# A change to a kernel

A Trainium2 kernel in raw Bass. Each change is traced through the code before it is run; then its result is given, and at the end why.

## The inputs

From the reference program:

~~~python
kernel_name = 'mk_adaln_d1_jaxref_r4_600426'
_drawn_inputs = setup_inputs
def setup_inputs(seed: int=0):
    np.random.seed(seed)
    _w = jnp.asarray
    def _L0_attn_setup():
        import jax, jax.numpy as jnp
        import numpy as np
        D_MODEL = 256
        N_HEADS = 16
        D_HEAD = 64
        B, S = (8, 256)
        EPS = 1.1920929e-07
        key = jax.random.key(seed)
        k1, k2, k3 = jax.random.split(key, 3)
        x = jax.random.normal(k1, (B, S, D_MODEL), dtype=jnp.float32)
        W_qkv = jax.random.normal(k2, (3 * N_HEADS * D_HEAD, D_MODEL), dtype=jnp.float32) * 0.02
        b_qkv = jnp.zeros((3 * N_HEADS * D_HEAD,), dtype=jnp.float32)
        W_o = jax.random.normal(k3, (D_MODEL, N_HEADS * D_HEAD), dtype=jnp.float32) * 0.02
        b_o = jnp.zeros((D_MODEL,), dtype=jnp.float32)
        return {'x': x, 'W_qkv': W_qkv, 'b_qkv': b_qkv, 'W_o': W_o, 'b_o': b_o}
    _L0_attn_in = _L0_attn_setup()
    def _L0_ffn_setup():
        import jax, jax.numpy as jnp
        import numpy as np
        B, S, D, H, E = (8, 512, 256, 1024, 16)
        key = jax.random.key(seed)
        ks = jax.random.split(key, 4)
        sd = 1.0 / np.sqrt(D).astype(np.float32)
        sh = 1.0 / np.sqrt(H).astype(np.float32)
        return {'x': jax.random.normal(ks[0], (B, S, D), jnp.float32), 'Wg': jax.random.normal(ks[1], (D, E), jnp.float32) * sd, 'bg': jnp.zeros((E,), jnp.float32), 'W1': jax.random.normal(ks[2], (E, D, H), jnp.float32) * sd, 'b1': jnp.zeros((E, H), jnp.float32), 'W2': jax.random.normal(ks[3], (E, H, D), jnp.float32) * sh, 'b2': jnp.zeros((E, D), jnp.float32)}
    _L0_ffn_in = _L0_ffn_setup()
    _L0_c = _w((lambda *s: np.random.randn(*s).astype(np.float32) * 0.05)(4, 256))
    _L0_wmod = _w((lambda *s: np.random.randn(*s).astype(np.float32) * 0.05)(256, 6 * 256) * 256 ** (-0.5))
    _d = {'L0_attn_x': _L0_attn_in['x'], 'L0_attn_W_qkv': _L0_attn_in['W_qkv'], 'L0_attn_b_qkv': _L0_attn_in['b_qkv'], 'L0_attn_W_o': _L0_attn_in['W_o'], 'L0_attn_b_o': _L0_attn_in['b_o'], 'L0_ffn_Wg': _L0_ffn_in['Wg'], 'L0_ffn_bg': _L0_ffn_in['bg'], 'L0_ffn_W1': _L0_ffn_in['W1'], 'L0_ffn_b1': _L0_ffn_in['b1'], 'L0_ffn_W2': _L0_ffn_in['W2'], 'L0_ffn_b2': _L0_ffn_in['b2'], 'L0_c': _L0_c, 'L0_wmod': _L0_wmod}
    _x0 = _d['L0_attn_x']
    _d['L0_attn_x'] = jax.random.normal(jax.random.fold_in(jax.random.key(seed), 1), (4, 1024, 256), dtype=_x0.dtype)
    del _x0
    return _d
def setup_inputs(seed=0):
    import zlib
    import numpy as np
    out = dict(_drawn_inputs(seed))
    spreads = {'L0_attn_b_qkv': (0.0, 0.333),
     'L0_attn_b_o': (0.0, 0.296),
     'L0_ffn_bg': (0.0, 0.501),
     'L0_ffn_b1': (0.0, 0.8),
     'L0_ffn_b2': (0.0, 0.8)}
    factors = {'L0_attn_W_qkv': 4.907}
    for name, (base, spread) in spreads.items():
        noise = np.random.default_rng([zlib.crc32(name.encode()), seed]).standard_normal(out[name].shape)
        drawn = base * np.exp(spread * noise) if base else spread * noise
        out[name] = jnp.asarray(drawn.astype(out[name].dtype))
    for name, factor in factors.items():
        out[name] = (out[name] * factor).astype(out[name].dtype)
    return out
~~~

## The kernel

This version passes the check below. Parts that the changes do not touch are left out, as marked.

~~~python
from contextlib import ExitStack
import concourse.bass as bass
from concourse import mybir
P = 128
B, S, D = 4, 1024, 256
H, DH = 16, 64
PAIRS = H // 2
NG = B * PAIRS
TPB = S // P
NT = B * TPB
NC = D // P
NE, HID = 16, 1024
NM = HID // P
CAP = B * S // NE
HALF = 512
# ... lines 16 to 19 left out
LN_EPS = 1e-5
# ... lines 21 to 40 left out
SA, CA, GA, SB, CB, GB = range(6)
# ... lines 42 to 54 left out
        self.seg, self.b, self.j, self.pp, self.before, self.since = seg, b, j, pp, before, since
# ... lines 56 to 75 left out
EOFF = [sum(S - k * P for k in range(kb)) for kb in range(TPB + 1)]
def piece_use(st, piece):
    kind, half = piece
# ... lines 79 to 97 left out
    for b, j0, j1, halves, parts in SEGS[:k]:
# ... lines 99 to 103 left out
    for k, (b, j0, j1, halves, parts) in enumerate(SEGS):
        before = rises_before(k)
# ... lines 106 to 128 left out
def adaln_block(nc, x_d, wqk_d, wv_d, bv_d, wo_d, bo_d, wg_d, bg_d, w1_d, b1_d, w2_d, b2_d, c_d, wmod_d, out_d):
    keep = ExitStack()
    with keep:
# ... lines 132 to 134 left out
        def sb(name, shape, dt=F32, stack=keep):
# ... lines 136 to 140 left out
            return stack.enter_context(nc.sbuf_tensor(name, shape, dt))
        def sem(name):
            return keep.enter_context(nc.semaphore(name))
        mod_s = dram("mod_s", [B, 6 * D])
        z_s = dram("z_s", [NG, P, S])
# ... lines 146 to 148 left out
        modB = sb("modB", [P, B, 6, D])
# ... lines 150 to 152 left out
        mhalf = sb("mhalf", [P, 1])
# ... lines 154 to 169 left out
        E = sb("E", [P, 2, EOFF[TPB]], stack=att)
        XQ = sb("XQ", [P, 2, 2, S], F32R, stack=att)
        XK = sb("XK", [P, 2, 2, S], F32R, stack=att)
        sb("room_for_experts", [P, 2264], stack=att)
        V = sb("V", [P, TPB, 2, P], stack=att)
# ... lines 175 to 178 left out
        mask = sb("mask", [P, S], stack=att)
        hTh = sb("hTh", [P, 2, NC, S], F32R, stack=att)
        hTl = sb("hTl", [P, 2, NC, S], F32R, stack=att)
# ... lines 182 to 189 left out
        zs = sb("zs", [P, S], stack=att)
# ... lines 191 to 193 left out
        hn = sb("hn", [P, D], stack=att)
# ... lines 195 to 199 left out
        lms = sb("lms", [P, 1], stack=att)
        lrr = sb("lrr", [P, 1], stack=att)
        wmod = E[:, 0, :]
        wmod2 = E[:, 1, :]
# ... lines 204 to 211 stand in the diff
        room = E[:, 0, 2 * S:3 * S]
        wst = room[:, 0:6 * TPB].rearrange("p (t k) -> p t k", t=TPB)
        wmv = room[:, 6 * TPB:8 * TPB].rearrange("p (t k) -> p t k", t=TPB)
        wve, wrs, wss, wms, wrr = (room[:, k * TPB:(k + 1) * TPB] for k in range(8, 13))
        att.close()
        top[0] = place["E"]
# ... lines 218 to 240 left out
        assert top[0] <= place["zs"]
# ... lines 242 to 255 left out
        SC = [keep.enter_context(nc.psum_tensor(f"SC{h}", [P, S], F32)) for h in range(2)]
        Z = keep.enter_context(nc.psum_tensor("Z", [P, S], F32))
        XA = keep.enter_context(nc.psum_tensor("XA", [P, HALF], F32))
        XB = keep.enter_context(nc.psum_tensor("XB", [P, HALF], F32))
# ... lines 260 to 268 left out
        wv_lead = sem("wv_lead")
        wv_split = sem("wv_split")
        xln_in = [sem(f"xln_in{k}") for k in range(2)]
        zx_in = [sem(f"zx_in{k}") for k in range(2)]
# ... lines 273 to 280 stand in the diff
        setup = sem("setup")
        silu_done = sem("silu_done")
        mod_mm = sem("mod_mm")
        mod_rows = sem("mod_rows")
        setup_split = sem("setup_split")
        wo_in = sem("wo_in")
        xw_in = sem("xw_in")
        modb0_in = sem("modb0_in")
        wide = sem("wide")
        wide_ve = sem("wide_ve")
        wide_rs = sem("wide_rs")
# ... lines 292 to 298 left out
        wide_lo = sem("wide_lo")
# ... lines 300 to 337 left out
        def load_expert(eng, e, k):
            eng.dma_start(W1[:, k, :, :], w1_d[e].rearrange("(c p) n -> p c n", p=P)).then_inc(we_in[k], 16)
            eng.dma_start(W2[:, k, :, :], w2_d[e].rearrange("(m p) n -> p m n", p=P)).then_inc(we_in[k], 16)
            eng.dma_start(b1t[:, k, :], b1_d[e]).then_inc(we_in[k], 16)
            eng.dma_start(b2B[:, k, :], b2_d[e].unsqueeze(0).broadcast_to([P, D])).then_inc(we_in[k], 16)
# ... lines 343 to 361 stand in the diff
            sp.dma_start(bgB[:, :], bg_d.broadcast_to([P, NE])).then_inc(const_in, 16)
            sp.wait_ge(blank_set, 2)
            sp.wait_ge(wide_ss, 2)
            sp.dma_start(woT[:, :, :], wo_d).then_inc(wo_in, 16)
            def load_tail(st):
                sp.wait_ge(s["wsplit"], st.of("wsplit", 1))
                sp.wait_ge(wv_split, B * COUPLES + 1)
# ... lines 369 to 375 left out
                sp.dma_start(th[:, 0, D:2 * D], x_d[T0]).then_inc(tail_x, 16)
                sp.dma_start(th[:, 1:TAIL, D:2 * D], x_d[T0 + 1:NT].rearrange("t p d -> p t d")).then_inc(tail_x, 16)
# ... lines 378 to 380 left out
            def step(st):
                g = st.g
                if st.has("post"):
# ... lines 384 to 392 left out
                    sp.dma_start(xp[:, st.pp, :], x_d[t]).then_inc(zx_in[st.pp], 16)
                    if isinstance(st.b, int) and st.b == B:
# ... lines 395 to 403 left out
                if st.has("ln"):
                    sp.wait_ge(s["xn"], st.n("xn"))
                    settle(sp, sp_passed)
                    sp.dma_start(xln[:, st.pp, :], x_d[(st.b + 1) * TPB + st.i]).then_inc(xln_in[st.pp], 16)
# ... lines 408 to 412 left out
                if st.has("proj"):
# ... lines 414 to 416 left out
                    if isinstance(st.b, int) and st.b == 1 and isinstance(st.j, int):
# ... lines 418 to 460 left out
                    settle(sp, sp_passed)
                    load_slots(e, k)
                    load_expert(sp, e, k)
        @block.tensor
# ... lines 465 to 479 stand in the diff
                    for t in range(TPB // 2):
# ... lines 481 to 487 stand in the diff
                used = {"a": 0, "b": 0}
                def aux(which):
                    bank, free, name = (XA, auxa_free, "auxa") if which == "a" else (XB, auxb_free, "auxb")
                    pe.wait_ge(free, st.of(name, used[which]))
                    used[which] += 1
                    return bank
                def project(kind, half):
                    which, use = piece_use(st, (kind, half))
                    bank = aux(which)
                    assert used[which] == use
# ... lines 498 to 503 stand in the diff
                        for c in range(NC):
                            for n, (w, x) in enumerate(terms):
                                last = pe.matmul(bank[:, :], w[:, pp, c * QK + col:c * QK + col + P],
                                                 x[:, st.b % 2, c, half * HALF:(half + 1) * HALF],
                                                 start=(c == 0 and n == 0), stop=(c == NC - 1 and n == 2))
                    else:
                        if half == 0:
                            pe.wait_ge(wv_split, st.b * COUPLES + st.j + 1)
                        for t in range(2):
                            tok = (2 * half + t) * P
                            for c in range(NC):
                                for n, (w, x) in enumerate(((Wvh, hTh), (Wvl, hTh), (Wvh, hTl))):
                                    last = pe.matmul(bank[:, t * CV:(t + 1) * CV], x[:, st.b % 2, c, tok:tok + P],
# ... lines 517 to 519 left out
                def score(kb):
# ... lines 521 to 523 left out
                    spans = [(lo, HALF), (HALF, S)] if lo < HALF else [(lo, S)]
                    for n, (a, z) in enumerate(spans):
                        at = COLUMN[kb] + a - lo
                        for t, (kp, qp) in enumerate(((0, 0), (0, 1), (1, 0))):
                            for h in range(2):
                                rows = slice(DH * h, DH * h + DH)
# ... lines 530 to 533 left out
                def weigh(group):
# ... lines 535 to 540 left out
                    for kb in SETS[group]:
                        lo = kb * P
                        spans = [(lo, HALF), (HALF, S)] if lo < HALF else [(lo, S)]
                        for a, z in spans:
                            for h in range(2):
                                last = pe.matmul(Z[DH * h:DH * h + DH, a:z], vs[:, kb, DH * h:DH * h + DH],
                                                 E[:, h, EOFF[kb] + a - lo:EOFF[kb] + z - lo], start=(kb == 0),
                                                 stop=(kb == (3 if z == HALF else TPB - 1)))
                    last.then_inc(s["pv"], 1)
                def transpose_tile(x, which, ready):
                    bank = aux(which)
                    pe.wait_ge(s[ready], st.of(ready, 1))
                    for c in range(NC):
                        last = pe.transpose(bank[:, c * P:(c + 1) * P], x[:, c * P:(c + 1) * P], ident[:, :])
                    last.then_inc(auxa_full if which == "a" else auxb_full, 1)
                for v, visit in enumerate(VISITS):
# ... lines 557 to 559 left out
                    if st.has("post") and v == 5:
                        bank = aux("b")
# ... lines 562 to 569 left out
                    if st.has("post") and v == 1:
                        if isinstance(st.b, int) and st.b == 1:
                            pe.wait_ge(wo_in, 16)
                        bank = aux("a")
# ... lines 574 to 589 left out
            def project_out(n):
                u0, size = GROUPS[n]
                pe.wait_ge(*((tail_z0, 16) if n == 0 else (tail_z, 32)))
                for u in range(u0, u0 + size):
                    bank = Z[:, 0:D] if u == 0 else SC[(u - 1) // 4][:, (u - 1) % 4 * D:((u - 1) % 4 + 1) * D]
# ... lines 595 to 618 left out
            def ranks(lot):
# ... lines 620 to 625 left out
                pe.matmul(XA[:, 0:(t1 - t0) * NE], tri[:, :], flat, start=True, stop=True)
                pe.matmul(XB[:, 0:(t1 - t0) * NE], ones[:, :], flat, start=True, stop=True).then_inc(prefix_mm, 1)
# ... lines 628 to 641 left out
            xbT = [XA, XB]
            hid = [SC[0][:, 0:HALF], SC[0][:, HALF:S], SC[1][:, 0:HALF], SC[1][:, HALF:S]]
            yps = [Z[:, 0:HALF], Z[:, HALF:S]]
            def hidden(e, j, k):
                pe.wait_ge(we_in[k], 64 * (j + 1))
                pe.wait_ge(bT_done, e + 1)
                for m in range(4):
                    if not isinstance(e, int) or e > 0:
# ... lines 650 to 656 left out
            def transpose_rows(e, j, k):
                if not isinstance(e, int) or e > 1:
# ... lines 659 to 665 left out
            def expert(j, k):
                e = NW * j + k
                if not isinstance(e, int) or e + 1 < NE:
                    hidden(e + 1, j + (k + 1) // NW, (k + 1) % NW)
                if not isinstance(e, int) or e + 2 < NE:
# ... lines 671 to 679 left out
            transpose_rows(0, 0, 0)
            transpose_rows(1, 0, 1)
            hidden(0, 0, 0)
            run_experts(pe, expert)
# ... lines 684 to 690 stand in the diff
                for t in range(half * TPB // 2, (half + 1) * TPB // 2):
                    last = act.activation(xw[:, t, :], hw[:, t, :], ACT.Square, accum_out=wss[:, t:t + 1])
                last.then_inc(wide_ss, 1)
            for half in range(2):
                act.wait_ge(wide_turned, half + 1)
                act.activation(hTh[:, 0, :, half * HALF:(half + 1) * HALF], SC[half][:, :].rearrange("p (c t) -> p c t", c=NC),
                               ACT.Copy).then_inc(wide_hi, 1)
            def step(st):
                pp, ap = st.pp, st.att_par
                def exponentials(kb):
                    lo = kb * P
                    at = COLUMN[kb]
                    for h in range(2):
# ... lines 704 to 706 left out
                        act.activation(E[:, h, EOFF[kb]:EOFF[kb + 1]], SC[h][:, at:at + S - lo], ACT.Exp,
                                       bias=nm[:, h, kb:kb + 1], scale=-1.0,
                                       accum_out=rs[:, kb, h:h + 1]).then_inc(exp_done[h], 1)
                def take(kind, half):
                    which, use = piece_use(st, (kind, half))
                    bank, full, at_ = ((XB, auxb_full, st.of("auxb", use)) if which == "b" else
                                       (XA, auxa_full, st.of("auxa", use)))
                    act.wait_ge(full, at_)
                    if kind == "q" and half == 0:
                        act.wait_ge(s["wsplit"], st.of("wsplit", 1))
                    x, k = (XQ, 0) if kind == "q" else (XK, 1)
                    act.activation(x[:, pp, 0, half * HALF:(half + 1) * HALF], bank[:, :], ACT.Identity,
                                   bias=qkb[:, pp, k:k + 1], scale=-1.0 if k else 1.0).then_inc(s["hi"], 1)
                for v, visit in enumerate(VISITS):
                    if st.has("post") and v == 5:
                        act.wait_ge(auxb_full, st.of("auxb", turn_use(st)))
                        act.activation(h2T[:, :, :], XB[:, 0:D].rearrange("p (c t) -> p c t", c=NC), ACT.Copy).then_inc(auxb_free, 1)
# ... lines 724 to 729 left out
                    for kind, half in PIECES[pp].get(v, ()) if st.has("proj") else ():
                        if kind != "v":
                            take(kind, half)
                    if st.has("late") and v == 0:
                        act.wait_ge(s["pv"], st.of("pv", 1))
                        act.wait_ge(z_out, 16 * (st.g - 1))
                        act.activation(zs[:, :], Z[:, :], ACT.Copy).then_inc(s["zevac"], 1)
                        act.wait_ge(s["zevac"], st.of("zevac", 1))
                        if st.has("att"):
                            act.dma_start(z_s[st.g - 1], zs[:, :]).then_inc(z_out, 16)
                    if st.has("ln") and v == 5:
                        act.wait_ge(auxa_full, st.of("auxa", st.has("post") + 3 * st.has("proj") + 1))
                        act.activation(hTh[:, (st.b + 1) % 2, :, bass.ds(st.i * P, P)],
                                       XA[:, 0:D].rearrange("p (c t) -> p c t", c=NC), ACT.Copy).then_inc(s["hThi"], 1)
            run_steps(act, step)
            def turned(n):
                act.wait_ge(tail_turned, n + 1)
                size = GROUPS[n][1] * NC
                act.activation(tT[:, 0:size, :], Z[:, 0:size * P].rearrange("p (c t) -> p c t", c=size), ACT.Copy).then_inc(tail_tT, 1)
# ... lines 749 to 758 left out
            hid = [SC[0][:, 0:HALF], SC[0][:, HALF:S], SC[1][:, 0:HALF], SC[1][:, HALF:S]]
            xbT = [XA, XB]
# ... lines 761 to 763 left out
            def hidden(e, k):
                if not isinstance(e, int) or e > 1:
# ... lines 766 to 772 left out
            def expert(j, k):
                e = NW * j + k
                if not isinstance(e, int) or e + 1 < NE:
                    hidden(e + 1, (k + 1) % NW)
                if not isinstance(e, int) or e + 2 < NE:
# ... lines 778 to 783 left out
        def _(dve):
            start_counters(dve, [*negmax_done, auxa_free, y_done])
            start_counters(dve, [s[n] for n in ("vscaled", "rowinv", "xn", "lnve", "ms", "hn", "pve", "xn2", "dlink")])
            dve.wait_ge(c_exp, 1)
            dve.tensor_scalar(ec[:, :], ec[:, :], 1.0, None, ALU.add).then_inc(setup, 1)
            dve.wait_ge(setup, 1)
            dve.reciprocal(sc[:, :], ec[:, :]).then_inc(setup, 1)
# ... lines 791 to 836 stand in the diff
            for half in range(2):
                dve.wait_ge(wide_rr, half + 1)
                for t in range(half * TPB // 2, (half + 1) * TPB // 2):
                    last = dve.tensor_scalar(hw[:, t, :], hw[:, t, :], wrr[:, t:t + 1], None, ALU.mult)
                last.then_inc(wide_hn, 1)
            for half in range(2):
                cols = slice(half * HALF, (half + 1) * HALF)
                dve.wait_ge(wide_hi, half + 1)
                dve.tensor_tensor(hTl[:, 0, :, cols], SC[half][:, :].rearrange("p (c t) -> p c t", c=NC),
                                  hTh[:, 0, :, cols].bitcast(F32), ALU.subtract).then_inc(wide_lo, 1)
            dve.wait_ge(consts, 5)
            dve.wait_ge(const_in, 64)
            def step(st):
                pp, ap = st.pp, st.att_par
                links = [0]
                def link(ins):
                    links[0] += 1
                    ins.then_inc(s["dlink"], 1)
                    dve.wait_ge(s["dlink"], st.of("dlink", links[0]))
                def stats(x, stt, mv, ve):
                    link(dve.bn_stats(stt[:, :], x))
                    settle(dve, dve_passed)
                    link(dve.bn_aggr(mv[:, :], stt[:, :]))
                    return dve.tensor_scalar(ve[:, :], mv[:, 1:2], LN_EPS, None, ALU.add)
                def scale_values(group):
# ... lines 862 to 873 left out
                    dve.tensor_tensor(vs[:, k0:k1, :].rearrange("p k (h d) -> p k h d", h=2),
                                      V[:, k0:k1, ap, :].rearrange("p k (h d) -> p k h d", h=2),
                                      ri[:, k0:k1, :].unsqueeze(3).broadcast_to([P, k1 - k0, 2, DH]), ALU.mult).then_inc(s["vscaled"], 1)
                def take_values(piece):
                    which, use = piece_use(st, piece)
                    bank, free, full, name = (XB, auxb_free, auxb_full, "auxb") if which == "b" else (XA, auxa_free, auxa_full, "auxa")
                    half = piece[1]
                    dve.wait_ge(full, st.of(name, use))
                    dve.tensor_tensor(V[:, 2 * half:2 * half + 2, :, :].rearrange("p t a d -> p t (a d)"),
                                      bank[:, :].rearrange("p (t d) -> p t d", t=2),
                                      bvB[:, bass.ds(st.j * CV, CV)].unsqueeze(1).broadcast_to([P, 2, CV]), ALU.add).then_inc(free, 1)
                def reduce(kb, heads=(0, 1)):
                    lo = kb * P
                    at = COLUMN[kb]
                    for h in heads:
                        dve.wait_ge(scores_done[h], st.of("scores", kb + 1))
                        settle(dve, dve_passed)
                        dve.tensor_tensor_reduce(SC[h][:, at:at + S - lo], SC[h][:, at:at + S - lo], mask[:, 0:S - lo],
                                                 1.0, BIG, ALU.add, ALU.min, nm[:, h, kb:kb + 1]).then_inc(negmax_done[h], 1)
                def take_low(kind, half):
                    which, use = piece_use(st, (kind, half))
                    cols = slice(half * HALF, (half + 1) * HALF)
                    bank, free = (XB, auxb_free) if which == "b" else (XA, auxa_free)
                    order = [p for k in sorted(PIECES[pp]) for p in PIECES[pp][k] if p[0] != "v"]
                    dve.wait_ge(s["hi"], st.of("hi", order.index((kind, half)) + 1))
                    if kind == "q":
                        last = dve.scalar_tensor_tensor(XQ[:, pp, 1, cols], bank[:, :], qkb[:, pp, 0:1],
                                                        XQ[:, pp, 0, cols].bitcast(F32), ALU.add, ALU.subtract)
                    else:
                        last = dve.scalar_tensor_tensor(XK[:, pp, 1, cols], bank[:, :], qkb[:, pp, 1:2],
                                                        XK[:, pp, 0, cols].bitcast(F32), ALU.subtract, ALU.subtract,
# ... lines 905 to 916 left out
                if ln:
                    dve.wait_ge(s["rstd"], st.of("rstd", 1))
                    dve.wait_ge(s["h"], st.n("h"))
                    dve.tensor_scalar(xnb[:, :], xln[:, pp, :], lmv[:, 0:1], lrs[:, :], ALU.subtract,
                                      ALU.mult).then_inc(s["xn"], 1)
                if post:
                    dve.wait_ge(auxa_full, st.of("auxa", 1))
                    dve.wait_ge(s["x1"], st.n("x1"))
                    dve.tensor_tensor(pt[:, :], XA[:, 0:D], boB[:, :], ALU.add).then_inc(auxa_free, 1)
# ... lines 926 to 932 left out
                if post:
                    dve.wait_ge(s["prstd"], st.of("prstd", 1))
                    dve.wait_ge(s["h2"], st.n("h2"))
                    dve.tensor_scalar(xn2[:, :], x1[:, pp, :], pmv[:, 0:1], prs[:, :], ALU.subtract,
                                      ALU.mult).then_inc(s["xn2"], 1)
# ... lines 938 to 942 left out
                if ln:
                    dve.wait_ge(s["ss"], st.of("ss", 1))
                    dve.tensor_scalar(lms[:, :], lss[:, :], 1.0 / D, RMS_EPS, ALU.mult, ALU.add).then_inc(s["ms"], 1)
# ... lines 946 to 949 left out
                if ln:
                    dve.wait_ge(s["rr"], st.of("rr", 1))
                    dve.wait_ge(auxa_full, st.n("auxa"))
                    dve.tensor_scalar(hn[:, :], ha[:, :], lrr[:, :], None, ALU.mult).then_inc(s["hn"], 1)
# ... lines 954 to 970 left out
                if ln:
                    dve.wait_ge(s["hThi"], st.of("hThi", 1))
                    cols = bass.ds(st.i * P, P)
                    dve.tensor_tensor(hTl[:, (st.b + 1) % 2, :, cols], XA[:, 0:D].rearrange("p (c t) -> p c t", c=NC),
                                      hTh[:, (st.b + 1) % 2, :, cols].bitcast(F32), ALU.subtract).then_inc(auxa_free, 1)
# ... lines 976 to 982 left out
            def norm_tail(n):
                u0, size = GROUPS[n]
                tiles = slice(u0, u0 + size)
# ... lines 986 to 989 left out
                bank = Z[:, 0:D] if u0 == 0 else SC[(u0 - 1) // 4][:, (u0 - 1) % 4 * D:((u0 - 1) % 4 + size) * D]
# ... lines 991 to 999 left out
                dve.tensor_scalar(tve[:, 0:size], tmv[:, 0:size, 1], LN_EPS, None, ALU.add).then_inc(tail_ve, 1)
# ... lines 1001 to 1005 left out
                dve.tensor_tensor(h2_, h2_, each(modB[:, b, SB, :]), ALU.add).then_inc(tail_h2, 1)
            def tail_logits(n):
# ... lines 1008 to 1010 left out
                dve.tensor_tensor(logits[:, T0 + u0:T0 + u0 + size, :],
                                  Z[:, at:at + size * NE].rearrange("p (q e) -> p q e", q=size),
                                  bgB[:, :].unsqueeze(1).broadcast_to([P, size, NE]), ALU.add).then_inc(tail_logged, 1)
            def route_lot(lot):
                t0, t1 = LOTS[lot]
                tiles, count = slice(t0, t1), t1 - t0
                def wide(a):
# ... lines 1018 to 1022 left out
                dve.tensor_tensor(ra_, logits[:, tiles, :], wide(r1), ALU.subtract).then_inc(route_exp0, 1)
# ... lines 1024 to 1027 left out
                dve.tensor_tensor(oh_, rc_, wide(r2), ALU.is_equal).then_inc(onehot, 1)
# ... lines 1029 to 1082 left out
            def expert(j, k):
# ... lines 1084 to 1087 left out
                for b in range(B):
                    for i in range(2):
                        col = xb[:, k, i, GATE + b:GATE + b + 1]
                        if b == 0:
                            if not isinstance(e, int) or e > 0:
                                dve.wait_ge(fin, FIN * e)
                            last = dve.tensor_scalar(grow[:, i, :], modB[:, b, GB, :], col, None, ALU.mult)
                        else:
                            dve.wait_ge(fin, FIN * e + 2 * (b - 1) + i + 1)
                            last = dve.scalar_tensor_tensor(grow[:, i, :], modB[:, b, GB, :], col, grow[:, i, :],
                                                            ALU.mult, ALU.add)
                        last.then_inc(fin, 1)
                dve.wait_ge(y_mm, e + 1 + ONE)
                if not isinstance(e, int) or e > 1:
                    dve.wait_ge(out_done[k % 2], 32 * (NW // 2 * j + k // 2))
                rows = yb[:, k % 2, :, :]
                dve.tensor_tensor(rows, Z[:, (k % 2) * HALF:(k % 2 + 1) * HALF].rearrange("p (i d) -> p i d", i=2),
                                  b2B[:, k, :].unsqueeze(1).broadcast_to([P, 2, D]), ALU.add).then_inc(fin, 1)
                dve.wait_ge(fin, FIN * e + 2 * B + 1)
                dve.tensor_tensor(rows, rows, grow[:, :, :], ALU.mult).then_inc(fin, 1)
                dve.wait_ge(fin, FIN * e + 2 * B + 2)
                dve.tensor_tensor(rows, rows, xb[:, k, :, D:2 * D], ALU.add).then_inc(y_done, 1)
# ... lines 1110 to 1112 left out
        def _(pool):
            start_counters(pool, [s[n] for n in ("rstd", "h", "rr", "x1", "prstd", "h2", "plink", "wsplit")])
            pool.memset(ident[:, :], 0.0).then_inc(consts, 1)
            pool.memset(mask[:, :], 0.0).then_inc(consts, 1)
            pool.wait_ge(consts, 3)
            pool.affine_select(ident[:, :], ident[:, :], pattern=[[-1, P]], compare_op=ALU.not_equal, fill=1.0,
                               base=0, channel_multiplier=1).then_inc(consts, 1)
            pool.affine_select(mask[:, 0:P], mask[:, 0:P], pattern=[[1, P]], compare_op=ALU.is_ge, fill=BIG,
                               base=0, channel_multiplier=-1).then_inc(consts, 1)
# ... lines 1122 to 1124 left out
            def split_weights(par):
                pool.tensor_copy(qkb[:, par, 0:1], W[:, NC * QK:NC * QK + 1])
                pool.tensor_scalar(qkb[:, par, 1:2], W[:, NC * QK + 1:NC * QK + 2], -1.0, None, ALU.mult)
                return pool.tensor_copy(Wh[:, par, :], W[:, 0:NC * QK])
            def last_split(par):
                return pool.tensor_tensor(Wl[:, par, :], W[:, 0:NC * QK], Wh[:, par, :].bitcast(F32), ALU.subtract)
            def split_values_weights(n):
                pool.wait_ge(wv_in, 16 * n)
                settle(pool, pool_passed)
                pool.tensor_copy(Wvh[:, :], Wv[:, :]).then_inc(wv_lead, 1)
                pool.wait_ge(wv_lead, n)
                pool.tensor_tensor(Wvl[:, :], Wv[:, :], Wvh[:, :].bitcast(F32), ALU.subtract).then_inc(wv_split, 1)
            def step(st):
# ... lines 1138 to 1143 left out
                if st.has("ln"):
                    pool.wait_ge(s["lnve"], st.of("lnve", 1))
                    pool.tensor_tensor(lrs[:, :], lve[:, :], mhalf[:, :], ALU.pow).then_inc(s["rstd"], 1)
                    pool.wait_ge(s["xn"], st.of("xn", 1))
                    pool.wait_ge(s["hn"], st.n("hn"))
# ... lines 1149 to 1154 stand in the diff
                    pool.wait_ge(zx_in[pp], zx_count(st))
                    pool.wait_ge(post_out[pp], (zx_count(st) - 32) // 2 * 3 + ONE)
                    pool.tensor_tensor(x1[:, pp, :], pt[:, :], xp[:, pp, :], ALU.add).then_inc(s["x1"], 1)
                    pool.wait_ge(s["pve"], st.of("pve", 1))
                    pool.tensor_tensor(prs[:, :], pve[:, :], mhalf[:, :], ALU.pow).then_inc(s["prstd"], 1)
                    pool.wait_ge(s["xn2"], st.of("xn2", 1))
                    link(pool.tensor_tensor(h2[:, pp, :].unsqueeze(1), xn2[:, :].unsqueeze(1), modB[:, bass.ds(bt, 1), CB, :], ALU.mult))
                    pool.tensor_tensor(h2[:, pp, :].unsqueeze(1), h2[:, pp, :].unsqueeze(1), modB[:, bass.ds(bt, 1), SB, :], ALU.add).then_inc(s["h2"], 1)
                if st.has("ln"):
                    pool.wait_ge(s["ms"], st.of("ms", 1))
                    pool.tensor_tensor(lrr[:, :], lms[:, :], mhalf[:, :], ALU.pow).then_inc(s["rr"], 1)
                if st.has("proj"):
# ... lines 1167 to 1169 left out
                    settle(pool, pool_passed)
                    link(split_weights(1 - pp))
                    last_split(1 - pp).then_inc(s["wsplit"], 1)
                    if pp == 1:
                        pool.wait_ge(auxa_full, st.of("auxa", piece_use(st, ("v", 2))[1]))
# ... lines 1175 to 1194 stand in the diff
            pool.wait_ge(moe_const, 2)
            pool.affine_select(tri[:, :], ones[:, :], pattern=[[1, P]], compare_op=ALU.is_gt, fill=0.0,
                               base=0, channel_multiplier=-1).then_inc(moe_const, 1)
            pool.iota(revj[:, :], pattern=[[-1, NE]], base=NE, channel_multiplier=0,
# ... lines 1199 to 1203 left out
            def tail_pow(n, size=2):
                pool.wait_ge(tail_ve, n + 1)
                pool.tensor_tensor(trs[:, 0:size], tve[:, 0:size], mhalf[:, :].broadcast_to([P, size]), ALU.pow).then_inc(tail_rs, 1)
# ... lines 1207 to 1236 left out
            def expert(j, k):
                e = NW * j + k
                pool.wait_ge(xb_in[k], 16 * (j + 1))
                if not isinstance(e, int) or e > 1:
                    pool.wait_ge(out_done[k % 2], 32 * (NW // 2 * j + k // 2))
                settle(pool, pool_passed)
                pool.tensor_copy(tok[:, k % 2, :].unsqueeze(2), xb[:, k, :, TOKEN:TOKEN + 1]).then_inc(tok_ok, 1)
# ... lines 1244 to 1287 left out
~~~

## The check

Each version is built for the chip and then run in the instruction-level simulator with its race detector on. The run must end, and the outputs must be finite and agree with the reference within bounds. A version can fail by a data race, a semaphore race, a deadlock, NaN or inf, wrong values, a read of memory that it has not written, or a refusal by the build. The simulator fills memory that was never written with NaN and refuses most reads of bytes that still belong to an earlier tile.

## Change 1, to the kernel above

~~~diff
--- before.py
+++ after.py
@@ -204,8 +204,9 @@
         cT = sb("cT", [P, NC * B], stack=att)
         ec = sb("ec", [P, NC * B], stack=att)
         sc = sb("sc", [P, NC * B], stack=att)
-        modr = V[0:B, :, :, :].rearrange("p a b c -> p (a b c)")[:, 0:6 * D]
-        sgn = zs[0:B, 0:2 * D].rearrange("p (a d) -> p a d", a=2)
+        one = hn[0:1, 0:P]
+        modr = E[0:B, 1, 2 * S:2 * S + 6 * D]
+        sgn = zs[0:B, 0:4 * D].rearrange("p (a g d) -> p a g d", a=2, g=2)
         blank = zt[:, :, :, :].rearrange("p a c t -> p (a c t)")[:, 0:FILL * ROW]
         xw = woT[:, :, :]
         hw = V[:, :, :, :].rearrange("p t a d -> p t (a d)")
@@ -273,8 +274,13 @@
         z_out = sem("z_out")
         post_out = [sem(f"post_out{k}") for k in range(2)]
         const_in = sem("const_in")
+        c_in = sem("c_in")
+        mod_lead = sem("mod_lead")
         mod_in = sem("mod_in")
         mod_out = sem("mod_out")
+        mod_spread = sem("mod_spread")
+        xw_lead = sem("xw_lead")
+        one_set = sem("one_set")
         modb_in = sem("modb_in")
         consts = sem("consts")
         c_exp = sem("c_exp")
@@ -343,19 +349,27 @@
         @block.sync
         def _(sp):
             start_counters(sp, [*post_out])
-            sp.dma_start(cT[:, :], c_d).then_inc(mod_in, 16)
-            sp.dma_start(wmod[:, 0:6 * D], wmod_d[0]).then_inc(mod_in, 16)
-            sp.dma_start(wmod2[:, 0:6 * D], wmod_d[1]).then_inc(mod_in, 16)
+            sp.dma_start(cT[:, :], c_d).then_inc(c_in, 16)
+            sp.dma_start(wmod[:, 0:2 * D], wmod_d[0][:, 0:2 * D]).then_inc(mod_lead, 16)
+            sp.dma_start(wmod2[:, 0:2 * D], wmod_d[1][:, 0:2 * D]).then_inc(mod_lead, 16)
+            sp.dma_start(xw[:, 0:TPB // 2, :], x_d[0:TPB // 2].rearrange("t p d -> p t d")).then_inc(xw_lead, 16)
+            sp.dma_start(xw[:, TPB // 2:TPB, :], x_d[TPB // 2:TPB].rearrange("t p d -> p t d")).then_inc(xw_in, 16)
             sp.dma_start(W[:, :], wqk_d[0]).then_inc(w_in, 16)
+            sp.dma_start(wmod[:, 2 * D:6 * D], wmod_d[0][:, 2 * D:6 * D]).then_inc(mod_in, 16)
+            sp.dma_start(wmod2[:, 2 * D:6 * D], wmod_d[1][:, 2 * D:6 * D]).then_inc(mod_in, 16)
             sp.dma_start(Wv[:, :], wv_d[0]).then_inc(wv_in, 16)
-            sp.dma_start(xw, x_d[0:TPB].rearrange("t p d -> p t d")).then_inc(xw_in, 16)
-            sp.wait_ge(mod_rows, 6)
-            sp.dma_start(mod_s, modr).then_inc(mod_out, 16)
+            sp.wait_ge(mod_rows, 2)
+            sp.dma_start(mod_s[:, 0:2 * D], modr[:, 0:2 * D]).then_inc(mod_out, 16)
             sp.wait_ge(mod_out, 16)
-            sp.dma_start(modB[:, 0, :, :].rearrange("p k d -> p (k d)"),
-                         mod_s[0:1, :].broadcast_to([P, 6 * D])).then_inc(modb0_in, 16)
-            sp.dma_start(modB[:, 1:B, :, :].rearrange("p b k d -> p (b k d)"),
-                         mod_s[1:B, :].rearrange("b n -> (b n)").unsqueeze(0).broadcast_to([P, (B - 1) * 6 * D])).then_inc(modb_in, 16)
+            for b in range(1, B):
+                sp.dma_start(modB[:, b, 0:2, :].rearrange("p k d -> p (k d)"),
+                             mod_s[b:b + 1, 0:2 * D].broadcast_to([P, 2 * D])).then_inc(modb0_in, 16)
+            sp.wait_ge(mod_rows, 5)
+            sp.dma_start(mod_s[:, 2 * D:6 * D], modr[:, 2 * D:6 * D]).then_inc(mod_out, 16)
+            sp.wait_ge(mod_out, 32)
+            for b in range(B):
+                sp.dma_start(modB[:, b, 2:6, :].rearrange("p k d -> p (k d)"),
+                             mod_s[b:b + 1, 2 * D:6 * D].broadcast_to([P, 4 * D])).then_inc(modb_in, 16)
             sp.dma_start(bvB[:, :], bv_d.broadcast_to([P, PAIRS * P])).then_inc(const_in, 16)
             sp.dma_start(boB[:, :], bo_d.broadcast_to([P, D])).then_inc(const_in, 16)
             sp.dma_start(wg[:, :, :], wg_d).then_inc(const_in, 16)
@@ -465,15 +479,20 @@
         def _(pe):
             start_counters(pe, [*scores_done, s["pv"], auxa_full, auxb_full, y_mm])
             pe.wait_ge(silu_done, 1)
-            pe.wait_ge(mod_in, 48)
-            banks = [XA, XB, Z]
-            for k in range(3):
+            pe.wait_ge(mod_lead, 32)
+            def modulate(bank, k):
                 for c, w in enumerate((wmod, wmod2)):
-                    last = pe.matmul(banks[k][0:B, 0:HALF], sc[:, c * B:(c + 1) * B], w[:, k * HALF:(k + 1) * HALF],
+                    last = pe.matmul(bank[0:B, :], sc[:, c * B:(c + 1) * B], w[:, k * HALF:(k + 1) * HALF],
                                      start=(c == 0), stop=(c == NC - 1))
-            last.then_inc(mod_mm, 1)
-            pe.wait_ge(mod_rows, 6)
+                last.then_inc(mod_mm, 1)
+            modulate(XA[:, :], 0)
+            pe.wait_ge(mod_rows, 2)
             pe.wait_ge(consts, 5)
+            pe.wait_ge(one_set, 1)
+            pe.matmul(XB[:, :], one[:, :], modr[0:1, 0:2 * D], start=True, stop=True).then_inc(mod_spread, 1)
+            pe.wait_ge(mod_in, 32)
+            for k in (1, 2):
+                modulate(Z[:, (k - 1) * HALF:k * HALF], k)
             for half in range(2):
                 pe.wait_ge(wide_hn, half + 1)
                 for c in range(NC):
@@ -481,7 +500,7 @@
                         last = pe.transpose(SC[half][:, c * HALF + t * P:c * HALF + (t + 1) * P],
                                             hw[:, half * TPB // 2 + t, c * P:(c + 1) * P], ident[:, :])
                 last.then_inc(wide_turned, 1)
-            pe.wait_ge(wide_lo, 2)
+            pe.wait_ge(wide_lo, 1)
             pe.wait_ge(const_in, 64)
             def step(st):
                 g, pp, ap = st.g, st.pp, st.att_par
@@ -498,6 +517,8 @@
                     if kind == "q" and half == 0:
                         pe.wait_ge(s["wsplit"], st.of("wsplit", 1))
                         pe.wait_ge(auxa_free, st.n("auxa"))
+                    if isinstance(st.j, int) and st.g < 0 and (kind, half) == ("q", 1):
+                        pe.wait_ge(wide_lo, 2)
                     if kind in "qk":
                         terms = ((Wh, hTh), (Wh, hTl), (Wl, hTh))
                         col = 0 if kind == "q" else P
@@ -684,7 +705,7 @@
         @block.scalar
         def _(act):
             start_counters(act, [*exp_done, auxb_free, s["zevac"], s["hi"], s["ss"], s["hThi"]])
-            act.wait_ge(mod_in, 48)
+            act.wait_ge(c_in, 16)
             act.activation(ec[:, :], cT[:, :], ACT.Exp, scale=-1.0).then_inc(c_exp, 1)
             for half in range(2):
                 act.wait_ge(wide_h, half + 1)
@@ -791,46 +812,46 @@
             dve.wait_ge(setup, 2)
             dve.tensor_tensor(sc[:, :], sc[:, :], cT[:, :], ALU.mult).then_inc(silu_done, 1)
             dve.memset(mhalf[:, :], -0.5).then_inc(consts, 1)
+            dve.memset(one[:, :], 1.0).then_inc(one_set, 1)
             dve.wait_ge(mod_mm, 1)
-            for k in range(6):
-                src = [XA, XB, Z][k // 2][0:B, (k % 2) * D:(k % 2 + 1) * D]
-                dst = modr[:, k * D:(k + 1) * D]
-                if k in (SA, SB):
-                    dve.tensor_copy(dst, src).then_inc(mod_rows, 1)
-                elif k in (CA, CB):
-                    dve.tensor_scalar(dst, src, 1.0, None, ALU.add).then_inc(mod_rows, 1)
-                else:
-                    n = 2 + 4 * (k == GB)
-                    dve.wait_ge(mod_rows, k)
-                    dve.tensor_scalar(sgn[:, 0, :], src, 0.0, 2.0, ALU.is_ge, ALU.mult).then_inc(setup, 1)
-                    dve.wait_ge(setup, n + 1)
-                    dve.tensor_scalar(sgn[:, 0, :], sgn[:, 0, :], -1.0, None, ALU.add).then_inc(setup, 1)
-                    dve.tensor_scalar(sgn[:, 1, :], src, -1.0, 0.25, ALU.mult, ALU.max).then_inc(setup, 1)
-                    dve.wait_ge(setup, n + 3)
-                    dve.scalar_tensor_tensor(sgn[:, 1, :], src, 0.25, sgn[:, 1, :], ALU.max, ALU.max).then_inc(setup, 1)
-                    dve.wait_ge(setup, n + 4)
-                    dve.tensor_tensor(dst, sgn[:, 0, :], sgn[:, 1, :], ALU.mult).then_inc(mod_rows, 1)
-            dve.wait_ge(xw_in, 16)
-            for t in range(TPB):
-                dve.bn_stats(wst[:, t, :], xw[:, t, :]).then_inc(wide, 1)
-            for t in range(TPB):
-                dve.wait_ge(wide, t + 1)
-                dve.bn_aggr(wmv[:, t, :], wst[:, t, :]).then_inc(wide, 1)
-            dve.wait_ge(wide, 2 * TPB)
-            dve.tensor_scalar(wve, wmv[:, :, 1], LN_EPS, None, ALU.add).then_inc(wide_ve, 1)
-            dve.wait_ge(wide_rs, 1)
-            dve.wait_ge(mod_out, 16)
-            for t in range(TPB):
-                dve.tensor_scalar(hw[:, t, :], xw[:, t, :], wmv[:, t, 0:1], wrs[:, t:t + 1], ALU.subtract, ALU.mult).then_inc(wide, 1)
-            dve.wait_ge(modb0_in, 16)
+            dve.tensor_copy(modr[:, 0:D], XA[0:B, 0:D]).then_inc(mod_rows, 1)
+            dve.tensor_scalar(modr[:, D:2 * D], XA[0:B, D:2 * D], 1.0, None, ALU.add).then_inc(mod_rows, 1)
             halves = [slice(0, TPB // 2), slice(TPB // 2, TPB)]
             for half, tiles in enumerate(halves):
+                dve.wait_ge(*((xw_lead, 16) if half == 0 else (xw_in, 16)))
+                for t in range(half * TPB // 2, (half + 1) * TPB // 2):
+                    dve.bn_stats(wst[:, t, :], xw[:, t, :]).then_inc(wide, 1)
+                for t in range(half * TPB // 2, (half + 1) * TPB // 2):
+                    dve.wait_ge(wide, half * TPB // 2 + t + 1)
+                    dve.bn_aggr(wmv[:, t, :], wst[:, t, :]).then_inc(wide, 1)
+                dve.wait_ge(wide, (half + 1) * TPB)
+                dve.tensor_scalar(wve[:, tiles], wmv[:, tiles, 1], LN_EPS, None, ALU.add).then_inc(wide_ve, 1)
+            spread = XB[:, :].rearrange("p (k d) -> p k d", k=2)
+            dve.wait_ge(mod_spread, 1)
+            for half, tiles in enumerate(halves):
+                dve.wait_ge(wide_rs, half + 1)
+                for t in range(half * TPB // 2, (half + 1) * TPB // 2):
+                    dve.tensor_scalar(hw[:, t, :], xw[:, t, :], wmv[:, t, 0:1], wrs[:, t:t + 1], ALU.subtract, ALU.mult).then_inc(wide, 1)
                 dve.wait_ge(wide, 2 * TPB + (half + 1) * TPB // 2 + half)
-                dve.tensor_tensor(hw[:, tiles, :], hw[:, tiles, :], modB[:, 0, CA, :].unsqueeze(1).broadcast_to([P, TPB // 2, D]),
+                dve.tensor_tensor(hw[:, tiles, :], hw[:, tiles, :], spread[:, CA:CA + 1, :].broadcast_to([P, TPB // 2, D]),
                                   ALU.mult).then_inc(wide, 1)
-                dve.wait_ge(wide, 3 * TPB + half + 1)
-                dve.tensor_tensor(hw[:, tiles, :], hw[:, tiles, :], modB[:, 0, SA, :].unsqueeze(1).broadcast_to([P, TPB // 2, D]),
+                dve.wait_ge(wide, 2 * TPB + (half + 1) * (TPB // 2 + 1))
+                dve.tensor_tensor(hw[:, tiles, :], hw[:, tiles, :], spread[:, SA:SA + 1, :].broadcast_to([P, TPB // 2, D]),
                                   ALU.add).then_inc(wide_h, 1)
+            raw = Z[0:B, :].rearrange("p (k d) -> p k d", k=4)
+            taken = modr[:, 2 * D:6 * D].rearrange("p (k d) -> p k d", k=4)
+            gate_in, gate_out = raw[:, 0:4:3, :], taken[:, 0:4:3, :]
+            dve.wait_ge(mod_mm, 3)
+            dve.tensor_copy(taken[:, SB - 2, :], raw[:, SB - 2, :]).then_inc(mod_rows, 1)
+            dve.tensor_scalar(taken[:, CB - 2, :], raw[:, CB - 2, :], 1.0, None, ALU.add).then_inc(mod_rows, 1)
+            dve.tensor_scalar(sgn[:, 0, :, :], gate_in, 0.0, 2.0, ALU.is_ge, ALU.mult).then_inc(setup, 1)
+            dve.wait_ge(setup, 3)
+            dve.tensor_scalar(sgn[:, 0, :, :], sgn[:, 0, :, :], -1.0, None, ALU.add).then_inc(setup, 1)
+            dve.tensor_scalar(sgn[:, 1, :, :], gate_in, -1.0, 0.25, ALU.mult, ALU.max).then_inc(setup, 1)
+            dve.wait_ge(setup, 5)
+            dve.scalar_tensor_tensor(sgn[:, 1, :, :], gate_in, 0.25, sgn[:, 1, :, :], ALU.max, ALU.max).then_inc(setup, 1)
+            dve.wait_ge(setup, 6)
+            dve.tensor_tensor(gate_out, sgn[:, 0, :, :], sgn[:, 1, :, :], ALU.mult).then_inc(mod_rows, 1)
             for half, tiles in enumerate(halves):
                 dve.wait_ge(wide_ss, half + 1)
                 dve.tensor_scalar(wms[:, tiles], wss[:, tiles], 1.0 / D, RMS_EPS, ALU.mult, ALU.add).then_inc(wide_ms, 1)
@@ -1149,6 +1170,8 @@
                     link(pool.tensor_tensor(ha[:, :], xnb[:, :], modB[:, st.b + 1, CA, :], ALU.mult))
                     pool.tensor_tensor(ha[:, :], ha[:, :], modB[:, st.b + 1, SA, :], ALU.add).then_inc(s["h"], 1)
                 if st.has("post"):
+                    if st.b == 1:
+                        pool.wait_ge(modb_in, 64)
                     bt = st.tile // TPB
                     pool.wait_ge(auxa_free, st.of("auxa", 1))
                     link(pool.tensor_tensor(pt[:, :].unsqueeze(1), pt[:, :].unsqueeze(1), modB[:, bass.ds(bt, 1), GA, :], ALU.mult))
@@ -1175,20 +1198,22 @@
                         pool.wait_ge(auxb_full, st.of("auxb", piece_use(st, ("v", 3))[1]))
                         pool.wait_ge(s["vscaled"], st.of("vscaled", LATE + 1))
                         split_values_weights(st.b * COUPLES + st.j + 2)
+            minus_halves = mhalf[:, :].broadcast_to([P, TPB])
+            pool.wait_ge(consts, 5)
+            for half in range(2):
+                tiles = slice(half * TPB // 2, (half + 1) * TPB // 2)
+                pool.wait_ge(wide_ve, half + 1)
+                pool.tensor_tensor(wrs[:, tiles], wve[:, tiles], minus_halves[:, tiles], ALU.pow).then_inc(wide_rs, 1)
             pool.wait_ge(w_in, 16)
             split_weights(0).then_inc(setup_split, 1)
             pool.wait_ge(setup_split, 1)
             last_split(0).then_inc(s["wsplit"], 1)
-            split_values_weights(1)
-            minus_halves = mhalf[:, :].broadcast_to([P, TPB])
-            pool.wait_ge(consts, 5)
-            pool.wait_ge(wide_ve, 1)
-            pool.tensor_tensor(wrs, wve, minus_halves, ALU.pow).then_inc(wide_rs, 1)
             for half in range(2):
                 tiles = slice(half * TPB // 2, (half + 1) * TPB // 2)
                 pool.wait_ge(wide_ms, half + 1)
                 pool.tensor_tensor(wrr[:, tiles], wms[:, tiles], minus_halves[:, tiles], ALU.pow).then_inc(wide_rr, 1)
-            pool.wait_ge(modb_in, 16)
+            split_values_weights(1)
+            pool.wait_ge(modb0_in, 48)
             run_steps(pool, step)
             pool.memset(ext[:, :, :], 0.0).then_inc(moe_const, 1)
             pool.memset(ones[:, :], 1.0).then_inc(moe_const, 1)
~~~

### Trace

1. Hunks in order.
 - Aliases: `one` is row 0 of `hn`, `modr` moves from V to E[0:4, 1, 2048:3584], `sgn` doubles to 1024 columns of `zs`.
 - Semaphores: `c_in`, `mod_lead`, `mod_spread`, `xw_lead` and `one_set` are added.
 - Sync: the loads of `wmod`, `wmod2` and `xw` are split; `mod_s` goes out in two parts; `modB` is filled by 3 + 4 DMAs, and modB[:, 0, 0:2] is not filled.
 - Tensor: `modulate` into XA, then Z; a one-row matmul into XB; `wide_lo` wait 1, then 2 at ("q", 1).
 - Scalar: waits `c_in`.
 - Vector: two-half layer norm reading XB; gates taken together from Z.
 - Pool: `modb_in` 64 in post, reordered preamble, `modb0_in` 48.

2. Aliases in E. EOFF[8] = 8192 - 3584 = 4608. `wmod2` uses plane 1, columns 0:1536; `modr` uses plane 1, 2048:3584; `room` is plane 0, 2048:3072. All are disjoint. `sgn` needs 4*256 = 1024 columns, exactly S. `hw` fills V, and `modr` no longer lies there, so removing `dve.wait_ge(mod_out, 16)` before the `hw` writes loses no protection.

3. Could exponentials overwrite `modr` while the second `mod_s` DMA reads it? Sync runs `sp.wait_ge(mod_out, 32)` before the four `const_in` DMAs, and PE waits `const_in` 64 before any step, hence before any score feeding Exp. The read of E has landed by then. The same chain covers `sgn` in `zs`.

4. Load counts. `mod_lead` gets 2*16 = 32 and is waited at 32; `mod_in` gets 32, waited at 32; `c_in`, `xw_lead` and `xw_in` each carry one DMA. Each wait asks for the full total. `mod_out` reaches 16 before its second DMA is issued. k=0 reads columns 0:512 (lead part), k=1 and 2 read 512:1536.

5. The broadcast matmul. `one[:, :]` is [1, 128], set by DVE and signalled by `one_set`; `modr[0:1, 0:2 * D]` is [1, 512], covered by `mod_rows` 2. Both start at partition 0, contraction 1, output 128 x 512 fp32: one 2 KiB bank. Both operands are fp32, so a product with 1.0 keeps the value. XB is wholly written before `mod_spread`. XA was last read by the two DVE ops counted in `mod_rows`. The new row shares bytes with `hn`, whose first real write is in DVE steps, after DVE has waited `mod_spread`, hence after the PE read.

6. `wide` by hand. Half 0: bn_stats gives 1..4, bn_aggr at t=0 waits 1, at t=3 waits 4, and leaves 8; the wait is 8. Half 1: stats 9..12; t=4 waits 4+4+1 = 9, t=7 waits 12; leaves 16, wait 16. Scaling half 0: 17..20, wait 16+4+0 = 20; multiply 21, wait 16+5 = 21. Half 1: 22..25, wait 16+8+1 = 25; multiply 26, wait 16+10 = 26. Every same-engine dependency has its producer's count. Pool's `wrs` halves wait `wide_ve` 1 and 2, and DVE waits `wide_rs` 1 and 2.

7. Does ScalarE's Square into `xw` hit DVE reads? `wide_h` 1 follows the reads of tiles 0:4, and DVE then reads tiles 4:8 only. The tiles are disjoint. The DVE multiply and add take one SBUF and one PSUM tensor (`spread`), within the one-PSUM-input limit. [P, 1, D] broadcasts to [P, 4, D]. Indices SA=0 and CA=1 match, and the 1.0 was added to CA.

8. XB reuse. PE's first step projection may write XB. Before it, `wide_hn` 2 depends on `wide_rr` 2, `wide_ms` 2, `wide_ss` 2 and `wide_h` 2, which follows the last `spread` read. Closed.

9. Gates. `modulate` increments `mod_mm` once per call: 1, 2, 3. DVE waits 3 before reading Z, so neither bank of Z is being written. The slice 0:4:3 names rows 0 and 3, meaning GA=2 and GB=5 after subtracting 2; rows 1 and 2 are SB and CB. `setup` stands at 2: wait 3, then two ops to 5, wait 5, then 6, wait 6. `mod_rows` goes 3, 4, 5. The arithmetic is the same sign times max(|g|, 0.25). The read crosses two banks, which the Trainium skill's advanced details allow in a single instruction. Z is not rewritten before `const_in` 64, which follows `mod_rows` 5.

10. Is there a cycle? DVE needs `mod_spread`; PE needs `mod_rows` 2, `consts` 5 and `one_set`, all issued earlier. Pool's fifth `consts` is DVE's `mhalf`, before that. PE needs `mod_in`, queued on sync before sync's first wait. Sync needs `mod_rows` 5, which needs `mod_mm` 3 and no later sync work. Pool's `wide_ms` wait follows `wrs`, so it holds back nothing DVE needs first. No cycle appears.

11. modB[:, 0, SA/CA] is unwritten. Printed readers of indices 0 and 1 are Pool's ln with `st.b + 1`; the x load uses `(st.b + 1) * TPB + st.i`, and batch 0 is done in the wide preamble, so batches 1..3 are read. These are covered by `modb0_in` 3*16 = 48. Indices 2:6 come from four DMAs, 64.

12. Is post guarded early enough? PE's own first-use guard `wo_in` is at `st.b == 1`, so post starts there, and Pool waits `modb_in` 64 before its first post op. Later tail and expert reads on DVE follow Pool's post signals such as `x1`. `st.b == 1` lacks the `isinstance` test, but `b` is read from the table `SEGS`, which points to an integer.

13. `wide_lo` 1 covers columns 0:512 of `hTl` and, through `wide_hi`, `hTh`. Do ("k", 1) or v pieces 2 and 3 come before ("q", 1) in the prologue? The table `PIECES` is left out, so the order cannot be settled. With ("q", 1) as the first second-half piece, the wait for 2 covers the rest of the step and all later ones.

14. Pool's preamble moves `split_values_weights(1)` last; PE guards v pieces with `wv_split`, so only timing moves.

15. No fault follows from the printed lines. The riskiest access is the prologue read of the second half of `hTl`, closed by `pe.wait_ge(wide_lo, 2)` if ("q", 1) leads; next is the late `modB` read, closed by `modb_in` 64. A pass is forecast, with a race at the prologue as the leading alternative.

Verdict before the run: it passes the check (chance of passing: 80 in 100).

### Result

The version passed the check. It also gave the right result on a Trainium2 chip.

## Why change 1 passed

A near version failed with a semaphore race:

~~~text
SemaphoreRace: Pool (I-8657) waits for semaphore $151 consts >= 3, which can be met by Pool (I-8652) (incremented it to 1), Pool (I-8653) (incremented it to 2), DVE (I-5828) (incremented it to 3) and also by Pool (I-8652) (incremented it to 1), DVE (I-5828) (incremented it to 3), DVE (I-5829) (incremented it to 4): on hardware the wait may pass after either.
~~~

From that version to this one:

~~~diff
--- before.py
+++ after.py
@@ -281,4 +281,5 @@
         mod_spread = sem("mod_spread")
         xw_lead = sem("xw_lead")
+        one_set = sem("one_set")
         modb_in = sem("modb_in")
         consts = sem("consts")
@@ -487,5 +488,6 @@
             modulate(XA[:, :], 0)
             pe.wait_ge(mod_rows, 2)
-            pe.wait_ge(consts, 6)
+            pe.wait_ge(consts, 5)
+            pe.wait_ge(one_set, 1)
             pe.matmul(XB[:, :], one[:, :], modr[0:1, 0:2 * D], start=True, stop=True).then_inc(mod_spread, 1)
             pe.wait_ge(mod_in, 32)
@@ -811,5 +813,5 @@
             dve.tensor_tensor(sc[:, :], sc[:, :], cT[:, :], ALU.mult).then_inc(silu_done, 1)
             dve.memset(mhalf[:, :], -0.5).then_inc(consts, 1)
-            dve.memset(one[:, :], 1.0).then_inc(consts, 1)
+            dve.memset(one[:, :], 1.0).then_inc(one_set, 1)
             dve.wait_ge(mod_mm, 1)
             dve.tensor_copy(modr[:, 0:D], XA[0:B, 0:D]).then_inc(mod_rows, 1)
@@ -864,5 +866,5 @@
                 dve.tensor_tensor(hTl[:, 0, :, cols], SC[half][:, :].rearrange("p (c t) -> p c t", c=NC),
                                   hTh[:, 0, :, cols].bitcast(F32), ALU.subtract).then_inc(wide_lo, 1)
-            dve.wait_ge(consts, 6)
+            dve.wait_ge(consts, 5)
             dve.wait_ge(const_in, 64)
             def step(st):
@@ -1198,5 +1200,5 @@
                         split_values_weights(st.b * COUPLES + st.j + 2)
             minus_halves = mhalf[:, :].broadcast_to([P, TPB])
-            pool.wait_ge(consts, 6)
+            pool.wait_ge(consts, 5)
             for half in range(2):
                 tiles = slice(half * TPB // 2, (half + 1) * TPB // 2)
~~~

The fragile place is the shared counter `consts`. Pool raises it with its memsets of `ident` and `mask`, then runs `pool.wait_ge(consts, 3)` before both `affine_select` calls. DVE supplies the other count with `dve.memset(mhalf[:, :], -0.5).then_inc(consts, 1)`. With exactly three increments possible before that wait, value 3 has one meaning: both memsets and `mhalf` are done. The two selects then make 4 and 5, so each `wait_ge(consts, 5)` means everything.

The near version also signalled `one` on `consts`. Four increments could then arrive before the wait for 3. The message shows it: Pool I-8652, I-8653 and DVE I-5828 meet it, but so do I-8652, I-5828 and I-5829, without I-8653. Likely I-8653 is the `mask` memset and I-5829 the `one` memset. The rule, stated by the message, is that different sets of increments must not be able to meet one wait.

This version writes `dve.memset(one[:, :], 1.0).then_inc(one_set, 1)`, and PE adds `pe.wait_ge(one_set, 1)` before the matmul that reads `one`. The three waits for 6 return to 5. The near version on a chip: not run.

The trace in hindsight. The forecast was right, but the trace never tested the early `consts` wait that the near version broke. Step 5 did name the line that matters, `one` "signalled by `one_set`", without asking why it has its own semaphore.

Step 10 is false: "Pool's fifth `consts` is DVE's `mhalf`". Two Pool memsets and `mhalf` make up the first three; the two `affine_select` calls are the fourth and fifth.

These counts recompute correctly: `wide` ends at 26, `setup` at 6, `mod_rows` at 5, `modb0_in` at 48 and `modb_in` at 64. Step 12 inferred where post starts and that `st.b` is an integer there; step 13 rested on the left-out `PIECES`. The passing run settles both doubts for this version as checked.

To carry over. When an added instruction signals on an existing counting semaphore, recount every wait on it, the early partial ones too: if an increment that a wait does not count is ordered neither after the wait nor after the increments it counts, different sets can meet it.
